# A change to a kernel

A Trainium2 kernel in raw Bass. Each change is traced through the code before it is run; then its result is given, and at the end why.

## The inputs

From the reference program:

~~~python
kernel_name = 'mk_cond_resid_d4_seqx_r2_0e01d8'
~~~

The reference program's inputs, by name, type and shape:

~~~text
x: float32 [128, 128, 512]
itok_B_0_7: int32 [128]
condB_deltat: float32 [128]
itok_B_0_63: int32 [128]
itok_B_0_8: int32 [128]
L0_cond_weight: float32 [8, 512, 512]
L0_cond_bias: float32 [8, 512]
L1_cond_amplitudes: float32 [64]
L1_cond_frequencies: float32 [64]
L2_cond_W: float32 [64, 512, 512]
L2_cond_b: float32 [64, 512]
L3_cond_W1: float32 [10, 512, 128]
L3_cond_b1: float32 [10, 128]
L3_cond_W2: float32 [10, 128, 512]
L3_cond_b2: float32 [10, 512]
L3_cond_gamma: float32 [10, 512]
L3_cond_beta: float32 [10, 512]
~~~

## The kernel

This version passes the check below. Parts that the changes do not touch are left out, as marked.

~~~python
import concourse.bass as bass
from concourse import mybir
from contextlib import ExitStack
fp32 = mybir.dt.float32
fp32r = mybir.dt.float32r
i32 = mybir.dt.int32
ALU = mybir.AluOpType
ACT = mybir.ActivationFunctionType
LN_EPS = 1e-5
PI = 3.14159265358979
PI_BELOW = 3.1415925
TWO_PI = (6.28125, 1.9350051879882812e-3, 3.0199159819388e-7)
ROUND = 12582912.0
def conditioned_residual_stack(
    nc: bass.Bass,
    xT: bass.AP,
    subject: bass.AP,
    category: bass.AP,
    language: bass.AP,
    delta_t: bass.AP,
    W0T: bass.AP,
    b0: bass.AP,
# ... lines 23 to 33 left out
):
    B, P, C, N = xT.shape
    S, D = b0.shape
    K = b2.shape[0]
    L, A = b1T.shape[1], b1T.shape[0]
    SOON, LATER = 8, B // 4
    XB, WB, BB, X3B, OB = 4, 3, 2, 4, 3
    LAST = B - 1
    WD = C * D
    PERIOD, AHEAD = 12, 4
    ctx = ExitStack()
    with ctx:
        def sb(name, shape, dt=fp32):
            return ctx.enter_context(nc.sbuf_tensor(name, shape, dt))
        def pb(name, shape):
            return ctx.enter_context(nc.psum_tensor(name, shape, fp32))
        def sem(name):
            return ctx.enter_context(nc.semaphore(name))
        wup_sb = sb("wup_sb", [A, L * D])
        bup_sb = sb("bup_sb", [P, L * D])
        gamma_sb = sb("gamma_sb", [P, L * D])
        beta_sb = sb("beta_sb", [P, L * D])
        b1_sb = sb("b1_sb", [A, L])
        ident = sb("ident", [P, P])
        signed_swap = sb("signed_swap", [N, N])
        ids = sb("ids", [1, 6 * B], i32)
        cos1 = sb("cos1", [N, B])
        sin1 = sb("sin1", [N, B])
        eps = sb("eps", [N, 1])
        minus_half = sb("minus_half", [N, 1])
        w0_in = sb("w0_in", [P, WD])
        b0_in = sb("b0_in", [P, D])
        w0_hi = sb("w0_hi", [P, WD], fp32r)
        w0_lo = sb("w0_lo", [P, WD], fp32r)
# ... lines 68 to 76 left out
        x1 = sb("x1", [N, D])
# ... lines 78 to 80 left out
        x3 = [sb(f"x3_{i}", [N, D]) for i in range(X3B)]
        x3b = [sb(f"x3b{i}", [N, D]) for i in range(2)]
        x3T = sb("x3T", [P, C * N])
# ... lines 84 to 89 left out
        ps_l0 = pb("ps_l0", [N, D])
        ps_mix = pb("ps_mix", [P, C * N])
        ps_l2 = pb("ps_l2", [N, D])
        ps_x3T = pb("ps_x3T", [P, C * N])
        ps_y = [pb(f"ps_y{i}", [N, D]) for i in range(2)]
        ps_hT = pb("ps_hT", [A, N])
        ps_diag = pb("ps_diag", [N, N])
        stats_cols = sb("stats_cols", [P, 16])
        icols = stats_cols[:, 8:12].bitcast(i32)
        cols = stats_cols[:, 0:5]
        dt_col, amp_col, freq_col = (stats_cols[:, n:n + 1] for n in (5, 6, 7))
        key_col, rank, earlier = (stats_cols[:, n:n + 1] for n in (12, 13, 14))
        irows = x3[0][:, 0:2 * B].bitcast(i32)
        place_row = x3[0][:, 2 * B:3 * B]
        subject_row = x3[0][:, 3 * B:4 * B]
        key_row = x3T[:, 0:B]
        compared = x3T[:, B:2 * B]
        same = x3T[:, 2 * B:3 * B]
        dt_wide = x3T[:, 3 * B:4 * B]
        onehot = hT[:, :]
        reached = mix[:, :]
        ang, turns, angle_sin, angle_cos = (x1[:, n * B:(n + 1) * B] for n in range(4))
        dt_sb, power, sine, cosine = (x3[X3B - 1][:, n * B:(n + 1) * B] for n in range(4))
        subjects_loaded = sem("subjects_loaded")
        small_loaded = sem("small_loaded")
        bup_loaded = sem("bup_loaded")
        wup_loaded = sem("wup_loaded")
        b1_loaded = sem("b1_loaded")
        beta_loaded = sem("beta_loaded")
        gamma_loaded = sem("gamma_loaded")
        w0_loaded = sem("w0_loaded")
# ... lines 121 to 126 left out
        consts_made = sem("consts_made")
        places_made = sem("places_made")
        onehot_made = sem("onehot_made")
        sorted_done = sem("sorted_done")
        ids_made = sem("ids_made")
        dt_made = sem("dt_made")
        power_made = sem("power_made")
        chained = sem("chained")
        angles_reduced = sem("angles_reduced")
        trig_made = sem("trig_made")
        coef_made = sem("coef_made")
        w0_folded = sem("w0_folded")
        w0_hi_made = [sem(f"w0_hi_made{half}") for half in range(2)]
        w0_lo_made = sem("w0_lo_made")
        b0_made = sem("b0_made")
# ... lines 142 to 151 left out
        diag_made = sem("diag_made")
# ... lines 153 to 171 left out
        def sample_of(eng, s):
            return eng.value_load(ids[0:1, bass.ds(s, 1)], min_val=0, max_val=B - 1)
        def subject_of(eng, s):
            return eng.value_load(ids[0:1, bass.ds(B + s, 1)], min_val=0, max_val=S - 1)
        def category_of(eng, s):
            return eng.value_load(ids[0:1, bass.ds(2 * B + s, 1)], min_val=0, max_val=K - 1)
        def language_of(eng, s):
            return eng.value_load(ids[0:1, bass.ds(3 * B + s, 1)], min_val=0, max_val=L - 1)
        def is_first(eng, s):
            return eng.value_load(ids[0:1, bass.ds(4 * B + s, 1)], min_val=0, max_val=1)
        def ordinal_of(eng, s):
            return eng.value_load(ids[0:1, bass.ds(5 * B + s, 1)], min_val=1, max_val=S)
        def diagonal_of(tile):
            return bass.AP(tile[:, :].tensor, 0, [[WD, P], [D + P, C], [1, P]])
        def landed(s, n):
            return 16 * (s // n + 1)
        halves = (slice(0, WD // 2), slice(WD // 2, WD))
        @block.sync
        def _(sp):
# ... lines 191 to 195 left out
            def loads_of(j, s, n):
                return (s - j) * (16 // n) + 16 * (j // n) + 16
            def fetch_w0(sub):
                sp.dma_start(w0_in[:, :], W0T[bass.ds(sub, 1)].rearrange("o p c d -> p (o c d)")).then_inc(w0_loaded, 16)
                sp.dma_start(b0_in[:, :], b0[bass.ds(sub, 1)].rearrange("o d -> (o d)").partition_broadcast(P))\
                    .then_inc(w0_loaded, 16)
            def load_w0(s):
                first, sub, ordinal = is_first(sp, s), subject_of(sp, s), ordinal_of(sp, s)
                with sp.If(first):
                    sp.wait_ge(w0_lo_made, 2 * ordinal)
                    sp.wait_ge(b0_made, ordinal)
                    fetch_w0(sub)
            def load_x(s, k, j):
                if k >= XB:
                    sp.wait_ge(x_lo_made, s - XB + 1)
                sp.dma_start(x_in[j % XB][:, :], xT[bass.ds(sample_of(sp, s), 1)].rearrange("o p c n -> p (o c n)"))\
                    .then_inc(x_loaded[j % XB], 16)
            def load_w2(s, k, j):
                cat = category_of(sp, s) if k > 0 else sp.value_load(icols[0:1, 2:3], min_val=0, max_val=K - 1)
                if k >= WB:
                    sp.wait_ge(w2_lo_made, 2 * s - 2 * WB + 2)
                sp.dma_start(w2_in[j % WB][:, :], W2[bass.ds(cat, 1)].rearrange("o p c d -> p (o c d)"))\
                    .then_inc(w2_loaded[j % WB], 16)
            def load_b2(s, k, j):
                cat = category_of(sp, s) if k > 0 else sp.value_load(icols[0:1, 2:3], min_val=0, max_val=K - 1)
                if k >= BB:
                    sp.wait_ge(x3_made, s - BB + 1)
                sp.dma_start(b2_in[j % BB][:, :], b2[bass.ds(cat, 1)].rearrange("o d -> (o d)").partition_broadcast(P))\
                    .then_inc(b2_loaded[j % BB], 16)
            def load_w1(s, k, j):
                lang = language_of(sp, s) if k > 0 else sp.value_load(icols[0:1, 3:4], min_val=0, max_val=L - 1)
                if k >= 2:
                    sp.wait_ge(hT_done, s - 1)
                sp.dma_start(w1_in[j % 2][:, :], W1[:, bass.ds(lang, 1)].rearrange("p o c a -> p (o c a)"))\
                    .then_inc(w1_loaded[j % 2], 16)
            def store_out(s, j):
                sample = sample_of(sp, s)
                sp.wait_ge(out_made, s + 1)
                sp.dma_start(out[bass.ds(sample, 1)].rearrange("o n d -> n (o d)"), yb[j % OB][:, :])\
                    .then_inc(out_stored[j % OB], 16)
            sp.dma_start(x_in[0][:, :], xT[0:1].rearrange("o p c n -> p (o c n)")).then_inc(x_loaded[0], 16)
            sp.wait_ge(subjects_loaded, 16)
            fetch_w0(sp.value_load(irows[0:1, B:B + 1], min_val=0, max_val=S - 1))
            sp.wait_ge(small_loaded, 16 * 6)
            load_w2(0, 0, 0)
            load_b2(0, 0, 0)
            load_w1(0, 0, 0)
            sp.wait_ge(ids_made, 2)
            load_x(1, 1, 1)
            load_w2(1, 1, 1)
            load_b2(1, 1, 1)
            sp.dma_start(bup_sb[:, :], bup.rearrange("l d -> (l d)").partition_broadcast(P)).then_inc(bup_loaded, 16)
            load_x(2, 2, 2)
            load_w0(1)
            load_w1(1, 1, 1)
            sp.dma_start(wup_sb[:, :], Wup.rearrange("p l d -> p (l d)")).then_inc(wup_loaded, 16)
            load_w2(2, 2, 2)
            sp.dma_start(beta_sb[:, :], beta.rearrange("l d -> (l d)").partition_broadcast(P)).then_inc(beta_loaded, 16)
            load_x(3, 3, 3)
            load_w0(2)
            sp.dma_start(gamma_sb[:, :], gamma.rearrange("l d -> (l d)").partition_broadcast(P))\
                .then_inc(gamma_loaded, 16)
            load_w0(3)
            def step(s, k, j):
                if k < LAST - 2:
                    load_w2(s + 3, k + 3, j + 3)
                if k < LAST - 1:
                    load_b2(s + 2, k + 2, j + 2)
                if k >= 2:
                    store_out(s - 2, j - 2)
                if k < LAST - 3:
                    load_x(s + 4, k + 4, j + 4)
                    load_w0(s + 4)
                if k < LAST - 1:
                    load_w1(s + 2, k + 2, j + 2)
# ... lines 271 to 282 left out
        def _(pool):
            pool.iota(icols[:, 0:1], pattern=[[0, 1]], base=0, channel_multiplier=1).then_inc(places_made, 1)
            pool.iota(irows[:, 0:B], pattern=[[1, B]], base=0, channel_multiplier=0).then_inc(places_made, 1)
            pool.memset(ident[:, :], 0.0).then_inc(zeroed, 1)
# ... lines 287 to 290 left out
            pool.affine_select(out=ident[:, :], in_=ident[:, :], compare_op=ALU.not_equal, fill=1.0,
                               base=0, pattern=[[-1, P]], channel_multiplier=1).then_inc(consts_made, 1)
            pairs = signed_swap[:, :].rearrange("p (f e) -> p e f", e=2)
            pool.affine_select(out=pairs[:, 1], in_=pairs[:, 1], compare_op=ALU.not_equal, fill=1.0,
                               base=0, pattern=[[-2, N // 2]], channel_multiplier=1).then_inc(consts_made, 1)
            pool.affine_select(out=pairs[:, 0], in_=pairs[:, 0], compare_op=ALU.not_equal, fill=-1.0,
                               base=-1, pattern=[[-2, N // 2]], channel_multiplier=1).then_inc(consts_made, 1)
            pool.wait_ge(consts_made, 3)
            def powers(places):
                pool.tensor_tensor(power[:, places], amp_col.broadcast_to([N, places.stop - places.start]),
                                   dt_sb[:, places], ALU.pow).then_inc(power_made, 1)
            def fold_w0(s):
                if s == 0:
                    pool.wait_ge(w0_loaded, 32)
                    pool.tensor_tensor(diagonal_of(w0_in), diagonal_of(w0_in),
                                       ident[:, :].unsqueeze(1).broadcast_to([P, C, P]), ALU.add).then_inc(w0_folded, 1)
                    return
                first = is_first(pool, s)
                with pool.If(first):
                    ordinal = ordinal_of(pool, s)
                    pool.wait_ge(w0_loaded, 32 * ordinal)
                    pool.tensor_tensor(diagonal_of(w0_in), diagonal_of(w0_in),
                                       ident[:, :].unsqueeze(1).broadcast_to([P, C, P]), ALU.add).then_inc(w0_folded, 1)
            def fold_w2(s):
                pool.wait_ge(w2_loaded[s % WB], landed(s, WB))
                pool.tensor_tensor(diagonal_of(w2_in[s % WB]), diagonal_of(w2_in[s % WB]),
                                   ident[:, :].unsqueeze(1).broadcast_to([P, C, P]), ALU.add).then_inc(w2_folded, 1)
            def rest_of_x(s):
                pool.wait_ge(x_hi_made, s + 1)
                pool.tensor_tensor(x_lo[s % 2][:, :], x_in[s % XB][:, :], x_hi[s % 2][:, :].bitcast(fp32),
                                   ALU.subtract).then_inc(x_lo_made, 1)
            def inverse_deviation(s):
                pool.wait_ge(mean_made, s + 1)
                pool.tensor_tensor(var_eps[:, :], mean_var[:, 1:2], eps[:, :], ALU.add).then_inc(var_eps_made, 1)
                if s >= 1:
                    pool.wait_ge(out_made, s)
                pool.wait_ge(var_eps_made, s + 1)
                pool.tensor_tensor(rstd[:, :], var_eps[:, :], minus_half[:, :], ALU.pow).then_inc(rstd_made, 1)
            def add_up_bias(s, lang):
                pool.wait_ge(x3_made, s + 1)
                if s >= 2:
                    pool.wait_ge(y_made, s - 1)
                pool.tensor_tensor(x3b[s % 2][:, :], x3[s % X3B][:, :], bup_sb[:, bass.ds(lang * D, D)], ALU.add)\
                    .then_inc(x3bias_made, 1)
            def add_beta(s, lang):
                pool.wait_ge(x3T_done, s + 1)
                pool.wait_ge(x3bias_made, s + 1)
                pool.tensor_tensor(x3[s % X3B][:, :], x3[s % X3B][:, :], beta_sb[:, bass.ds(lang * D, D)], ALU.add)\
                    .then_inc(x3beta_made, 1)
            rest_of_x(0)
            fold_w0(0)
            pool.wait_ge(dt_made, 1)
            powers(slice(0, SOON))
            fold_w2(0)
            pool.wait_ge(ids_made, 2)
            rest_of_x(1)
            fold_w2(1)
            powers(slice(SOON, LATER))
            fold_w0(1)
            fold_w0(2)
            powers(slice(LATER, B))
            pool.wait_ge(bup_loaded, 16)
            for s in range(B):
                if s >= 2:
                    inverse_deviation(s - 2)
                if s < LAST - 1:
                    pool.wait_ge(w2_lo_made, 2 * s + 2)
                    rest_of_x(s + 2)
                    fold_w2(s + 2)
                lang = language_of(pool, s)
                add_up_bias(s, lang)
                if s == 0:
                    pool.wait_ge(beta_loaded, 16)
                add_beta(s, lang)
                if s < LAST - 2:
                    fold_w0(s + 3)
            inverse_deviation(LAST - 1)
            inverse_deviation(LAST)
        @block.scalar
        def _(act):
            def make_diag(s):
                if s >= 1:
                    act.wait_ge(mix_made, s)
                act.activation(ps_diag[:, :], ident[:, :], ACT.Copy, scale=cos1[:, s:s + 1]).then_inc(diag_made, 1)
            def round_x(s):
                if s >= 2:
                    act.wait_ge(l0_done, s - 1)
                act.wait_ge(x_loaded[s % XB], landed(s, XB))
                act.activation(x_hi[s % 2][:, :], x_in[s % XB][:, :], ACT.Copy).then_inc(x_hi_made, 1)
            def convert_w0():
                for n, half in enumerate(halves):
                    act.activation(w0_hi[:, half], w0_in[:, half], ACT.Copy).then_inc(w0_hi_made[n], 1)
                act.activation(b0_sb[:, :], b0_in[:, :], ACT.Copy).then_inc(b0_made, 1)
            def round_w0(s):
                if s == 0:
                    act.wait_ge(w0_folded, 1)
                    convert_w0()
                    return
                first = is_first(act, s)
                with act.If(first):
                    ordinal = ordinal_of(act, s)
                    act.wait_ge(w0_folded, ordinal)
                    act.wait_ge(l0_done, s)
                    act.wait_ge(x1_made, s)
                    convert_w0()
            def round_w2(s, n):
                if n == 0:
                    act.wait_ge(w2_folded, s + 1)
                    if s >= 1:
                        act.wait_ge(w2_lo_made, 2 * s)
                        act.wait_ge(l2_hi_done, s)
                act.activation(w2_hi[:, halves[n]], w2_in[s % WB][:, halves[n]], ACT.Copy).then_inc(w2_hi_made, 1)
            def round_x2T(s):
                if s >= 1:
                    act.wait_ge(l2_done, s)
                act.wait_ge(mix_done, s + 1)
                act.activation(x2T_hi[:, :], ps_mix[:, :], ACT.Copy).then_inc(x2T_hi_made, 1)
            def relu_hT(s, lang):
                if s >= 1:
                    act.wait_ge(up_done, s)
                act.wait_ge(hT_done, s + 1)
                act.activation(hT[:, :], ps_hT[:, :], ACT.Relu, bias=b1_sb[:, bass.ds(lang, 1)]).then_inc(hT_made, 1)
            def copy_x3T(s):
                if s >= 1:
                    act.wait_ge(hT_done, s)
                act.wait_ge(x3T_done, s + 1)
                act.activation(x3T[:, :], ps_x3T[:, :], ACT.Copy).then_inc(x3T_made, 1)
            act.dma_start(icols[:, 1:2], subject.rearrange("a b -> b a")).then_inc(small_loaded, 16)
            act.dma_start(dt_col, delta_t.rearrange("a b -> b a")).then_inc(small_loaded, 16)
            act.dma_start(amp_col, amp_tok).then_inc(small_loaded, 16)
            act.dma_start(freq_col, freq_tok).then_inc(small_loaded, 16)
            act.dma_start(b1_sb[:, :], b1T).then_inc(b1_loaded, 16)
            round_x(0)
            round_w0(0)
            act.wait_ge(angles_reduced, 1)
            act.activation(sine, angle_sin, ACT.Sin).then_inc(trig_made, 1)
            act.wait_ge(angles_reduced, 2)
            act.activation(cosine, angle_cos, ACT.Sin).then_inc(trig_made, 1)
            act.wait_ge(coef_made, 2)
            act.wait_ge(consts_made, 3)
            make_diag(0)
            round_w2(0, 0)
# ... lines 433 to 436 left out
            make_diag(1)
            act.wait_ge(b1_loaded, 16)
            for s in range(B):
                if s >= 1:
                    relu_hT(s - 1, language_of(act, s - 1))
                if s < LAST - 1:
                    round_x(s + 2)
                    if s == X3B - 1:
                        act.wait_ge(coef_made, 4)
                    make_diag(s + 2)
                if s < LAST:
                    round_w2(s + 1, 0)
                    round_w2(s + 1, 1)
                copy_x3T(s)
                if s < LAST - 1:
                    round_w0(s + 2)
                if s < LAST:
                    round_x2T(s + 1)
            relu_hT(LAST, language_of(act, LAST))
        @block.vector
        def _(dve):
            chain = [0]
            def link(ins):
                chain[0] += 1
                ins.then_inc(chained, 1)
                dve.wait_ge(chained, chain[0])
            dve.wait_ge(subjects_loaded, 16)
            dve.wait_ge(small_loaded, 16 * 6)
            dve.wait_ge(places_made, 2)
            link(dve.tensor_copy(cols[:, 0:4], icols[:, :]))
            link(dve.tensor_copy(place_row, irows[:, 0:B]))
            link(dve.tensor_copy(subject_row, irows[:, B:2 * B]))
            link(dve.scalar_tensor_tensor(out=key_row, in0=subject_row, scalar=float(B), in1=place_row,
                                          op0=ALU.mult, op1=ALU.add))
            link(dve.scalar_tensor_tensor(out=key_col, in0=cols[:, 1:2], scalar=float(B), in1=cols[:, 0:1],
                                          op0=ALU.mult, op1=ALU.add))
            link(dve.tensor_scalar(same, subject_row, subject_row[:, 0:1], None, ALU.is_equal))
            link(dve.scalar_tensor_tensor(out=key_row, in0=same, scalar=-float(S * B), in1=key_row,
                                          op0=ALU.mult, op1=ALU.add))
            link(dve.tensor_scalar(earlier, cols[:, 1:2], subject_row[:, 0:1], None, ALU.is_equal))
            link(dve.scalar_tensor_tensor(out=key_col, in0=earlier, scalar=-float(S * B), in1=key_col,
                                          op0=ALU.mult, op1=ALU.add))
            link(dve.tensor_scalar(compared, key_row, key_col, None, ALU.is_lt))
            link(dve.tensor_reduce(rank, compared, mybir.AxisListType.X, ALU.add))
            dve.tensor_scalar(onehot, place_row, rank, None, ALU.is_equal).then_inc(onehot_made, 1)
            dve.tensor_copy(dt_wide, dt_col.broadcast_to([P, P])).then_inc(onehot_made, 1)
            dve.tensor_scalar(reached, place_row, rank, None, ALU.is_ge).then_inc(onehot_made, 1)
            link(dve.tensor_scalar(compared, place_row, cols[:, 0:1], None, ALU.is_lt))
            link(dve.tensor_scalar(same, subject_row, cols[:, 1:2], None, ALU.is_equal))
            link(dve.tensor_tensor(same, same, compared, ALU.mult))
            link(dve.tensor_reduce(earlier, same, mybir.AxisListType.X, ALU.add))
            dve.tensor_scalar(cols[:, 4:5], earlier, 0.0, None, ALU.is_equal).then_inc(onehot_made, 1)
            dve.wait_ge(sorted_done, 1)
            dve.tensor_copy(ids[:, 0:4 * B], ps_l0[0:1, :]).then_inc(ids_made, 1)
            dve.tensor_copy(ids[:, 4 * B:6 * B], ps_l2[0:1, 0:2 * B]).then_inc(ids_made, 1)
            dve.tensor_copy(dt_sb, ps_mix[:, 0:B]).then_inc(dt_made, 1)
            dve.wait_ge(dt_made, 1)
            link(dve.tensor_scalar(ang, dt_sb, freq_col, None, ALU.mult))
            for red, shift in ((angle_sin, 0.0), (angle_cos, 0.25)):
                link(dve.tensor_scalar(turns, ang, 0.5 / PI, shift, ALU.mult, ALU.add))
                link(dve.tensor_scalar(turns, turns, ROUND, None, ALU.add))
# ... lines 498 to 502 left out
                                                  op0=ALU.mult, op1=ALU.add))
                link(dve.tensor_scalar(red, red, shift * 2 * PI, None, ALU.add))
                dve.tensor_scalar(red, red, PI_BELOW, -PI_BELOW, ALU.min, ALU.max).then_inc(angles_reduced, 1)
            def coefficients(places):
                dve.tensor_tensor(sin1[:, places], power[:, places], sine[:, places], ALU.mult).then_inc(coef_made, 1)
                link(dve.tensor_tensor(cosine[:, places], power[:, places], cosine[:, places], ALU.mult))
                dve.tensor_scalar(cos1[:, places], cosine[:, places], 1.0, None, ALU.add).then_inc(coef_made, 1)
            dve.wait_ge(power_made, 1)
            dve.wait_ge(trig_made, 2)
            coefficients(slice(0, SOON))
            dve.wait_ge(coef_made, 2)
            dve.wait_ge(consts_made, 3)
            def make_mix(s):
                if s >= 1:
                    dve.wait_ge(mix_done, s)
                dve.wait_ge(diag_made, s + 1)
                dve.scalar_tensor_tensor(out=mix[:, :], in0=signed_swap[:, :], scalar=sin1[:, s:s + 1],
                                         in1=ps_diag[:, :], op0=ALU.mult, op1=ALU.add).then_inc(mix_made, 1)
            def split_w0(ordinal):
                for n, half in enumerate(halves):
                    dve.wait_ge(w0_hi_made[n], ordinal)
                    dve.tensor_tensor(w0_lo[:, half], w0_in[:, half], w0_hi[:, half].bitcast(fp32),
                                      ALU.subtract).then_inc(w0_lo_made, 1)
            def rest_of_w0(s):
                if s == 0:
                    split_w0(1)
                    return
                first = is_first(dve, s)
                with dve.If(first):
                    ordinal = ordinal_of(dve, s)
                    dve.wait_ge(l0_done, s)
                    split_w0(ordinal)
            def rest_of_w2(s, n):
                half = halves[n]
                if s >= 1 and n == 0:
                    dve.wait_ge(l2_done, s)
                dve.wait_ge(w2_hi_made, 2 * s + n + 1)
                dve.tensor_tensor(w2_lo[:, half], w2_in[s % WB][:, half], w2_hi[:, half].bitcast(fp32),
                                  ALU.subtract).then_inc(w2_lo_made, 1)
            def finish_l0(s):
                if s >= 1:
                    dve.wait_ge(mix_done, s)
                dve.wait_ge(l0_done, s + 1)
                dve.tensor_tensor(x1[:, :], ps_l0[:, :], b0_sb[:, :], ALU.add).then_inc(x1_made, 1)
            def rest_of_x2T(s):
                if s >= 1:
                    dve.wait_ge(l2_done, s)
                dve.wait_ge(x2T_hi_made, s + 1)
                dve.tensor_tensor(x2T_lo[:, :], ps_mix[:, :], x2T_hi[:, :].bitcast(fp32), ALU.subtract)\
                    .then_inc(x2T_lo_made, 1)
            def finish_l2(s):
                dve.wait_ge(b2_loaded[s % BB], landed(s, BB))
                dve.wait_ge(l2_done, s + 1)
                dve.tensor_tensor(x3[s % X3B][:, :], ps_l2[:, :], b2_in[s % BB][:, :], ALU.add).then_inc(x3_made, 1)
            def statistics(s):
                y = ps_y[s % 2]
                dve.wait_ge(x3bias_made, s + 1)
                dve.wait_ge(up_done, s + 1)
                dve.tensor_tensor(y[:, :], y[:, :], x3b[s % 2][:, :], ALU.add).then_inc(y_made, 1)
                dve.wait_ge(y_made, s + 1)
                dve.bn_stats(stats[:, :], y[:, :]).then_inc(stats_made, 1)
                dve.wait_ge(stats_made, s + 1)
                dve.bn_aggr(mean_var[:, :], stats[:, :]).then_inc(mean_made, 1)
            def centre(s):
                lang = language_of(dve, s)
                y = ps_y[s % 2]
                dve.wait_ge(mean_made, s + 1)
                dve.scalar_tensor_tensor(out=y[:, :], in0=y[:, :], scalar=mean_var[:, 0:1],
                                         in1=gamma_sb[:, bass.ds(lang * D, D)],
                                         op0=ALU.subtract, op1=ALU.mult).then_inc(scaled_made, 1)
            def finish_norm(s):
                if s >= OB:
                    dve.wait_ge(out_stored[s % OB], landed(s, OB) - 16)
                dve.wait_ge(x3beta_made, s + 1)
                dve.wait_ge(scaled_made, s + 1)
                dve.wait_ge(rstd_made, s + 1)
                dve.scalar_tensor_tensor(out=yb[s % OB][:, :], in0=ps_y[s % 2][:, :], scalar=rstd[:, 0:1],
                                         in1=x3[s % X3B][:, :], op0=ALU.mult, op1=ALU.add).then_inc(out_made, 1)
            make_mix(0)
            rest_of_w0(0)
            finish_l0(0)
            rest_of_w0(1)
            for s in range(B):
                rest_of_x2T(s)
                rest_of_w2(s, 0)
                rest_of_w2(s, 1)
                if s < LAST:
                    make_mix(s + 1)
                if s == 2:
                    dve.wait_ge(gamma_loaded, 16)
                if s >= 2:
                    centre(s - 2)
                finish_l2(s)
                if s >= 2:
                    finish_norm(s - 2)
                if s < LAST:
                    finish_l0(s + 1)
                if s == X3B - 2:
                    dve.wait_ge(power_made, 3)
                    coefficients(slice(SOON, B))
                    dve.wait_ge(coef_made, 4)
                if s >= 1:
                    statistics(s - 1)
                if s < LAST - 1:
                    rest_of_w0(s + 2)
            centre(LAST - 1)
            finish_norm(LAST - 1)
            statistics(LAST)
            centre(LAST)
            finish_norm(LAST)
        @block.tensor
        def _(pe):
            pe.wait_ge(onehot_made, 4)
            for n in range(4):
                pe.matmul(ps_l0[0:1, n * B:(n + 1) * B], cols[:, n:n + 1], onehot, start=True, stop=True)
            pe.matmul(ps_l2[0:1, 0:B], cols[:, 4:5], onehot, start=True, stop=True)
            pe.matmul(ps_l2[0:1, B:2 * B], cols[:, 4:5], reached, start=True, stop=True)
            pe.matmul(ps_mix[:, 0:B], dt_wide, onehot, start=True, stop=True).then_inc(sorted_done, 1)
            pe.wait_ge(ids_made, 2)
            def l0_front(s, ordinal):
                pe.wait_ge(w0_hi_made[0], ordinal)
                pe.wait_ge(w0_hi_made[1], ordinal)
                if s >= 1:
                    pe.wait_ge(x1_made, s)
                pe.wait_ge(x_hi_made, s + 1)
                for c in range(C):
                    pe.matmul(ps_l0[:, :], x_hi[s % 2][:, c * N:(c + 1) * N], w0_hi[:, c * D:(c + 1) * D],
                              start=(c == 0), stop=False)
                pe.wait_ge(x_lo_made, s + 1)
                for c in range(C // 2):
                    pe.matmul(ps_l0[:, :], x_lo[s % 2][:, c * N:(c + 1) * N], w0_hi[:, c * D:(c + 1) * D],
                              start=False, stop=False)
            def l0_back(s, ordinal):
                for c in range(C // 2, C):
                    pe.matmul(ps_l0[:, :], x_lo[s % 2][:, c * N:(c + 1) * N], w0_hi[:, c * D:(c + 1) * D],
                              start=False, stop=False)
                pe.wait_ge(b0_made, ordinal + 1)
                pe.wait_ge(w0_lo_made, 2 * ordinal + 2)
                for c in range(C):
                    mm = pe.matmul(ps_l0[:, :], x_hi[s % 2][:, c * N:(c + 1) * N], w0_lo[:, c * D:(c + 1) * D],
                                   start=False, stop=(c == C - 1))
                mm.then_inc(l0_done, 1)
            def rotate(s):
                if s >= 1:
                    pe.wait_ge(x2T_lo_made, s)
                pe.wait_ge(mix_made, s + 1)
                pe.wait_ge(x1_made, s + 1)
                for c in range(C):
                    mm = pe.matmul(ps_mix[:, c * N:(c + 1) * N], x1[:, c * P:(c + 1) * P], mix[:, :],
                                   start=True, stop=True)
                mm.then_inc(mix_done, 1)
            def l2(s):
                if s >= 1:
                    pe.wait_ge(x3_made, s)
                pe.wait_ge(w2_hi_made, 2 * s + 2)
                pe.wait_ge(x2T_hi_made, s + 1)
                for c in range(C):
                    pe.matmul(ps_l2[:, :], x2T_hi[:, c * N:(c + 1) * N], w2_hi[:, c * D:(c + 1) * D],
                              start=(c == 0), stop=False)
                pe.wait_ge(x2T_lo_made, s + 1)
                for c in range(C):
                    mm = pe.matmul(ps_l2[:, :], x2T_lo[:, c * N:(c + 1) * N], w2_hi[:, c * D:(c + 1) * D],
                                   start=False, stop=False)
                mm.then_inc(l2_hi_done, 1)
                for c in range(C):
                    if c in (0, C // 2):
                        pe.wait_ge(w2_lo_made, 2 * s + 1 + c // (C // 2))
                    mm = pe.matmul(ps_l2[:, :], x2T_hi[:, c * N:(c + 1) * N], w2_lo[:, c * D:(c + 1) * D],
                                   start=False, stop=(c == C - 1))
                mm.then_inc(l2_done, 1)
            def transpose_x3(s):
                if s >= 1:
                    pe.wait_ge(x3T_made, s)
                pe.wait_ge(x3_made, s + 1)
                for c in range(C):
                    mm = pe.transpose(ps_x3T[:, c * N:(c + 1) * N], x3[s % X3B][:, c * P:(c + 1) * P], ident[:, :])
                mm.then_inc(x3T_done, 1)
            def down(s):
                pe.wait_ge(w1_loaded[s % 2], landed(s, 2))
                if s >= 1:
                    pe.wait_ge(hT_made, s)
                pe.wait_ge(x3T_made, s + 1)
                for c in range(C):
                    mm = pe.matmul(ps_hT[:, :], w1_in[s % 2][:, c * A:(c + 1) * A], x3T[:, c * N:(c + 1) * N],
                                   start=(c == 0), stop=(c == C - 1))
                mm.then_inc(hT_done, 1)
            def up(s, lang):
                if s >= 2:
                    pe.wait_ge(out_made, s - 1)
                pe.wait_ge(hT_made, s + 1)
                pe.matmul(ps_y[s % 2][:, :], hT[:, :], wup_sb[:, bass.ds(lang * D, D)], start=True, stop=True)\
                    .then_inc(up_done, 1)
            pe.wait_ge(dt_made, 1)
            pe.wait_ge(consts_made, 3)
            l0_front(0, 1)
            l0_back(0, 1)
            rotate(0)
            for s in range(B):
                if s < LAST:
                    ordinal = ordinal_of(pe, s + 1)
                    l0_front(s + 1, ordinal)
                l2(s)
                lang_before = language_of(pe, s - 1) if s >= 1 else None
                if s < LAST:
                    l0_back(s + 1, ordinal)
                transpose_x3(s)
                if s == 1:
                    pe.wait_ge(wup_loaded, 16)
                if s >= 1:
                    up(s - 1, lang_before)
# ... lines 713 to 716 left out
def kernel(**inputs):
# ... lines 718 to 723 left out
    B, N, D = x.shape
    P = 128
    C = D // P
    def feature_major(w):
        n, _, cols = w.shape
        return w.reshape(n, C, P, cols).transpose(0, 2, 1, 3)
# ... lines 730 to 751 left out
    for name in arrays:
        arrays[name] = _np.ascontiguousarray(arrays[name])
        args.append(nc.dram_tensor(name, arrays[name].shape, _mybir.dt.from_np(arrays[name].dtype),
                                   kind="ExternalInput").ap())
    args.append(nc.dram_tensor("out", (B, N, D), fp32, kind="ExternalOutput").ap())
# ... lines 757 to 760 left out
~~~

## The check

Each version is built for the chip and then run in the instruction-level simulator with its race detector on. The run must end, and the outputs must be finite and agree with the reference within bounds. A version can fail by a data race, a semaphore race, a deadlock, NaN or inf, wrong values, a read of memory that it has not written, or a refusal by the build. The simulator fills memory that was never written with NaN and refuses most reads of bytes that still belong to an earlier tile.

## Change 1, to the kernel above

~~~diff
--- before.py
+++ after.py
@@ -36,7 +36,6 @@
     S, D = b0.shape
     K = b2.shape[0]
     L, A = b1T.shape[1], b1T.shape[0]
-    SOON, LATER = 8, B // 4
     XB, WB, BB, X3B, OB = 4, 3, 2, 4, 3
     LAST = B - 1
     WD = C * D
@@ -97,7 +96,7 @@
         stats_cols = sb("stats_cols", [P, 16])
         icols = stats_cols[:, 8:12].bitcast(i32)
         cols = stats_cols[:, 0:5]
-        dt_col, amp_col, freq_col = (stats_cols[:, n:n + 1] for n in (5, 6, 7))
+        dt_col = stats_cols[:, 5:6]
         key_col, rank, earlier = (stats_cols[:, n:n + 1] for n in (12, 13, 14))
         irows = x3[0][:, 0:2 * B].bitcast(i32)
         place_row = x3[0][:, 2 * B:3 * B]
@@ -105,11 +104,12 @@
         key_row = x3T[:, 0:B]
         compared = x3T[:, B:2 * B]
         same = x3T[:, 2 * B:3 * B]
-        dt_wide = x3T[:, 3 * B:4 * B]
         onehot = hT[:, :]
         reached = mix[:, :]
-        ang, turns, angle_sin, angle_cos = (x1[:, n * B:(n + 1) * B] for n in range(4))
-        dt_sb, power, sine, cosine = (x3[X3B - 1][:, n * B:(n + 1) * B] for n in range(4))
+        F = N // 2
+        amp_row, freq_row, sin_of, cos_of = (x3[1][:, n * N:(n + 1) * N] for n in range(4))
+        ang, turns, angle_sin, angle_cos = (x1[:, n * F:(n + 1) * F] for n in range(4))
+        power, sine, cosine = (x3[2][:, n * F:(n + 1) * F] for n in range(3))
         subjects_loaded = sem("subjects_loaded")
         small_loaded = sem("small_loaded")
         bup_loaded = sem("bup_loaded")
@@ -129,7 +129,8 @@
         onehot_made = sem("onehot_made")
         sorted_done = sem("sorted_done")
         ids_made = sem("ids_made")
-        dt_made = sem("dt_made")
+        coef_wide = sem("coef_wide")
+        coef_sorted = sem("coef_sorted")
         power_made = sem("power_made")
         chained = sem("chained")
         angles_reduced = sem("angles_reduced")
@@ -244,17 +245,12 @@
             load_x(1, 1, 1)
             load_w2(1, 1, 1)
             load_b2(1, 1, 1)
-            sp.dma_start(bup_sb[:, :], bup.rearrange("l d -> (l d)").partition_broadcast(P)).then_inc(bup_loaded, 16)
+            load_w1(1, 1, 1)
             load_x(2, 2, 2)
             load_w0(1)
-            load_w1(1, 1, 1)
-            sp.dma_start(wup_sb[:, :], Wup.rearrange("p l d -> p (l d)")).then_inc(wup_loaded, 16)
             load_w2(2, 2, 2)
-            sp.dma_start(beta_sb[:, :], beta.rearrange("l d -> (l d)").partition_broadcast(P)).then_inc(beta_loaded, 16)
             load_x(3, 3, 3)
             load_w0(2)
-            sp.dma_start(gamma_sb[:, :], gamma.rearrange("l d -> (l d)").partition_broadcast(P))\
-                .then_inc(gamma_loaded, 16)
             load_w0(3)
             def step(s, k, j):
                 if k < LAST - 2:
@@ -297,8 +293,9 @@
                                base=-1, pattern=[[-2, N // 2]], channel_multiplier=1).then_inc(consts_made, 1)
             pool.wait_ge(consts_made, 3)
             def powers(places):
-                pool.tensor_tensor(power[:, places], amp_col.broadcast_to([N, places.stop - places.start]),
-                                   dt_sb[:, places], ALU.pow).then_inc(power_made, 1)
+                n = places.stop - places.start
+                pool.tensor_tensor(power[:, places], amp_row[:, 2 * places.start:2 * places.stop:2],
+                                   dt_col.broadcast_to([P, n]), ALU.pow).then_inc(power_made, 1)
             def fold_w0(s):
                 if s == 0:
                     pool.wait_ge(w0_loaded, 32)
@@ -337,19 +334,19 @@
                 pool.wait_ge(x3bias_made, s + 1)
                 pool.tensor_tensor(x3[s % X3B][:, :], x3[s % X3B][:, :], beta_sb[:, bass.ds(lang * D, D)], ALU.add)\
                     .then_inc(x3beta_made, 1)
+            pool.wait_ge(small_loaded, 16 * 6)
+            powers(slice(0, F // 2))
             rest_of_x(0)
             fold_w0(0)
-            pool.wait_ge(dt_made, 1)
-            powers(slice(0, SOON))
+            powers(slice(F // 2, F))
             fold_w2(0)
             pool.wait_ge(ids_made, 2)
             rest_of_x(1)
             fold_w2(1)
-            powers(slice(SOON, LATER))
             fold_w0(1)
             fold_w0(2)
-            powers(slice(LATER, B))
             pool.wait_ge(bup_loaded, 16)
+            lang = None
             for s in range(B):
                 if s >= 2:
                     inverse_deviation(s - 2)
@@ -357,17 +354,26 @@
                     pool.wait_ge(w2_lo_made, 2 * s + 2)
                     rest_of_x(s + 2)
                     fold_w2(s + 2)
-                lang = language_of(pool, s)
+                lang_before, lang = lang, language_of(pool, s)
                 add_up_bias(s, lang)
-                if s == 0:
+                if s == 1:
                     pool.wait_ge(beta_loaded, 16)
-                add_beta(s, lang)
+                if s >= 1:
+                    add_beta(s - 1, lang_before)
                 if s < LAST - 2:
                     fold_w0(s + 3)
+            add_beta(LAST, lang)
             inverse_deviation(LAST - 1)
             inverse_deviation(LAST)
         @block.scalar
         def _(act):
+            act.dma_start(dt_col, delta_t.rearrange("a b -> b a")).then_inc(small_loaded, 16)
+            act.dma_start(amp_row, amp_tok.rearrange("n o -> (n o)").partition_broadcast(P)).then_inc(small_loaded, 16)
+            act.dma_start(freq_row, freq_tok.rearrange("n o -> (n o)").partition_broadcast(P)).then_inc(small_loaded, 16)
+            act.dma_start(icols[:, 1:2], subject.rearrange("a b -> b a")).then_inc(small_loaded, 16)
+            act.dma_start(b1_sb[:, :], b1T).then_inc(b1_loaded, 16)
+            def table(rows_dram):
+                return rows_dram.rearrange("l d -> (l d)").partition_broadcast(P)
             def make_diag(s):
                 if s >= 1:
                     act.wait_ge(mix_made, s)
@@ -415,17 +421,19 @@
                     act.wait_ge(hT_done, s)
                 act.wait_ge(x3T_done, s + 1)
                 act.activation(x3T[:, :], ps_x3T[:, :], ACT.Copy).then_inc(x3T_made, 1)
-            act.dma_start(icols[:, 1:2], subject.rearrange("a b -> b a")).then_inc(small_loaded, 16)
-            act.dma_start(dt_col, delta_t.rearrange("a b -> b a")).then_inc(small_loaded, 16)
-            act.dma_start(amp_col, amp_tok).then_inc(small_loaded, 16)
-            act.dma_start(freq_col, freq_tok).then_inc(small_loaded, 16)
-            act.dma_start(b1_sb[:, :], b1T).then_inc(b1_loaded, 16)
             round_x(0)
+            act.wait_ge(w0_loaded, 32)
+            act.dma_start(bup_sb[:, :], table(bup)).then_inc(bup_loaded, 16)
+            act.dma_start(wup_sb[:, :], Wup.rearrange("p l d -> p (l d)")).then_inc(wup_loaded, 16)
             round_w0(0)
+            act.dma_start(beta_sb[:, :], table(beta)).then_inc(beta_loaded, 16)
+            act.dma_start(gamma_sb[:, :], table(gamma)).then_inc(gamma_loaded, 16)
             act.wait_ge(angles_reduced, 1)
             act.activation(sine, angle_sin, ACT.Sin).then_inc(trig_made, 1)
             act.wait_ge(angles_reduced, 2)
             act.activation(cosine, angle_cos, ACT.Sin).then_inc(trig_made, 1)
+            act.wait_ge(coef_sorted, 1)
+            act.activation(sin1[:, :], ps_mix[:, 0:B], ACT.Copy).then_inc(coef_made, 1)
             act.wait_ge(coef_made, 2)
             act.wait_ge(consts_made, 3)
             make_diag(0)
@@ -441,15 +449,13 @@
                     relu_hT(s - 1, language_of(act, s - 1))
                 if s < LAST - 1:
                     round_x(s + 2)
-                    if s == X3B - 1:
-                        act.wait_ge(coef_made, 4)
                     make_diag(s + 2)
                 if s < LAST:
                     round_w2(s + 1, 0)
                     round_w2(s + 1, 1)
-                copy_x3T(s)
                 if s < LAST - 1:
                     round_w0(s + 2)
+                copy_x3T(s)
                 if s < LAST:
                     round_x2T(s + 1)
             relu_hT(LAST, language_of(act, LAST))
@@ -468,10 +474,10 @@
             link(dve.tensor_copy(subject_row, irows[:, B:2 * B]))
             link(dve.scalar_tensor_tensor(out=key_row, in0=subject_row, scalar=float(B), in1=place_row,
                                           op0=ALU.mult, op1=ALU.add))
-            link(dve.scalar_tensor_tensor(out=key_col, in0=cols[:, 1:2], scalar=float(B), in1=cols[:, 0:1],
-                                          op0=ALU.mult, op1=ALU.add))
             link(dve.tensor_scalar(same, subject_row, subject_row[:, 0:1], None, ALU.is_equal))
             link(dve.scalar_tensor_tensor(out=key_row, in0=same, scalar=-float(S * B), in1=key_row,
+                                          op0=ALU.mult, op1=ALU.add))
+            link(dve.scalar_tensor_tensor(out=key_col, in0=cols[:, 1:2], scalar=float(B), in1=cols[:, 0:1],
                                           op0=ALU.mult, op1=ALU.add))
             link(dve.tensor_scalar(earlier, cols[:, 1:2], subject_row[:, 0:1], None, ALU.is_equal))
             link(dve.scalar_tensor_tensor(out=key_col, in0=earlier, scalar=-float(S * B), in1=key_col,
@@ -479,19 +485,13 @@
             link(dve.tensor_scalar(compared, key_row, key_col, None, ALU.is_lt))
             link(dve.tensor_reduce(rank, compared, mybir.AxisListType.X, ALU.add))
             dve.tensor_scalar(onehot, place_row, rank, None, ALU.is_equal).then_inc(onehot_made, 1)
-            dve.tensor_copy(dt_wide, dt_col.broadcast_to([P, P])).then_inc(onehot_made, 1)
             dve.tensor_scalar(reached, place_row, rank, None, ALU.is_ge).then_inc(onehot_made, 1)
             link(dve.tensor_scalar(compared, place_row, cols[:, 0:1], None, ALU.is_lt))
             link(dve.tensor_scalar(same, subject_row, cols[:, 1:2], None, ALU.is_equal))
             link(dve.tensor_tensor(same, same, compared, ALU.mult))
             link(dve.tensor_reduce(earlier, same, mybir.AxisListType.X, ALU.add))
             dve.tensor_scalar(cols[:, 4:5], earlier, 0.0, None, ALU.is_equal).then_inc(onehot_made, 1)
-            dve.wait_ge(sorted_done, 1)
-            dve.tensor_copy(ids[:, 0:4 * B], ps_l0[0:1, :]).then_inc(ids_made, 1)
-            dve.tensor_copy(ids[:, 4 * B:6 * B], ps_l2[0:1, 0:2 * B]).then_inc(ids_made, 1)
-            dve.tensor_copy(dt_sb, ps_mix[:, 0:B]).then_inc(dt_made, 1)
-            dve.wait_ge(dt_made, 1)
-            link(dve.tensor_scalar(ang, dt_sb, freq_col, None, ALU.mult))
+            link(dve.tensor_scalar(ang, freq_row[:, ::2], dt_col, None, ALU.mult))
             for red, shift in ((angle_sin, 0.0), (angle_cos, 0.25)):
                 link(dve.tensor_scalar(turns, ang, 0.5 / PI, shift, ALU.mult, ALU.add))
                 link(dve.tensor_scalar(turns, turns, ROUND, None, ALU.add))
@@ -503,35 +503,34 @@
                                                   op0=ALU.mult, op1=ALU.add))
                 link(dve.tensor_scalar(red, red, shift * 2 * PI, None, ALU.add))
                 dve.tensor_scalar(red, red, PI_BELOW, -PI_BELOW, ALU.min, ALU.max).then_inc(angles_reduced, 1)
-            def coefficients(places):
-                dve.tensor_tensor(sin1[:, places], power[:, places], sine[:, places], ALU.mult).then_inc(coef_made, 1)
-                link(dve.tensor_tensor(cosine[:, places], power[:, places], cosine[:, places], ALU.mult))
-                dve.tensor_scalar(cos1[:, places], cosine[:, places], 1.0, None, ALU.add).then_inc(coef_made, 1)
-            dve.wait_ge(power_made, 1)
-            dve.wait_ge(trig_made, 2)
-            coefficients(slice(0, SOON))
-            dve.wait_ge(coef_made, 2)
+            dve.wait_ge(sorted_done, 1)
+            dve.tensor_copy(ids[:, 0:4 * B], ps_x3T[0:1, :]).then_inc(ids_made, 1)
+            dve.tensor_copy(ids[:, 4 * B:6 * B], ps_l2[0:1, 0:2 * B]).then_inc(ids_made, 1)
             dve.wait_ge(consts_made, 3)
+            def coefficients():
+                dve.wait_ge(power_made, 2)
+                dve.wait_ge(trig_made, 2)
+                for wide, trig in ((sin_of, sine), (cos_of, cosine)):
+                    dve.tensor_tensor(wide.rearrange("p (f e) -> p f e", e=2),
+                                      power.unsqueeze(2).broadcast_to([P, F, 2]),
+                                      trig.unsqueeze(2).broadcast_to([P, F, 2]), ALU.mult).then_inc(coef_wide, 1)
             def make_mix(s):
                 if s >= 1:
                     dve.wait_ge(mix_done, s)
                 dve.wait_ge(diag_made, s + 1)
                 dve.scalar_tensor_tensor(out=mix[:, :], in0=signed_swap[:, :], scalar=sin1[:, s:s + 1],
                                          in1=ps_diag[:, :], op0=ALU.mult, op1=ALU.add).then_inc(mix_made, 1)
-            def split_w0(ordinal):
-                for n, half in enumerate(halves):
-                    dve.wait_ge(w0_hi_made[n], ordinal)
-                    dve.tensor_tensor(w0_lo[:, half], w0_in[:, half], w0_hi[:, half].bitcast(fp32),
-                                      ALU.subtract).then_inc(w0_lo_made, 1)
-            def rest_of_w0(s):
-                if s == 0:
-                    split_w0(1)
-                    return
-                first = is_first(dve, s)
+            def split_w0(n, ordinal):
+                half = halves[n]
+                dve.wait_ge(w0_hi_made[n], ordinal)
+                dve.tensor_tensor(w0_lo[:, half], w0_in[:, half], w0_hi[:, half].bitcast(fp32),
+                                  ALU.subtract).then_inc(w0_lo_made, 1)
+            def rest_of_w0(s, first):
                 with dve.If(first):
                     ordinal = ordinal_of(dve, s)
                     dve.wait_ge(l0_done, s)
-                    split_w0(ordinal)
+                    split_w0(0, ordinal)
+                    split_w0(1, ordinal)
             def rest_of_w2(s, n):
                 half = halves[n]
                 if s >= 1 and n == 0:
@@ -578,16 +577,22 @@
                 dve.wait_ge(rstd_made, s + 1)
                 dve.scalar_tensor_tensor(out=yb[s % OB][:, :], in0=ps_y[s % 2][:, :], scalar=rstd[:, 0:1],
                                          in1=x3[s % X3B][:, :], op0=ALU.mult, op1=ALU.add).then_inc(out_made, 1)
+            split_w0(0, 1)
+            coefficients()
+            split_w0(1, 1)
+            dve.wait_ge(coef_sorted, 1)
+            dve.tensor_scalar(cos1[:, :], ps_hT[:, :], 1.0, None, ALU.add).then_inc(coef_made, 1)
+            dve.wait_ge(coef_made, 2)
             make_mix(0)
-            rest_of_w0(0)
             finish_l0(0)
-            rest_of_w0(1)
+            rest_of_w0(1, is_first(dve, 1))
             for s in range(B):
                 rest_of_x2T(s)
                 rest_of_w2(s, 0)
                 rest_of_w2(s, 1)
                 if s < LAST:
                     make_mix(s + 1)
+                first = is_first(dve, s + 2) if s < LAST - 1 else None
                 if s == 2:
                     dve.wait_ge(gamma_loaded, 16)
                 if s >= 2:
@@ -597,14 +602,10 @@
                     finish_norm(s - 2)
                 if s < LAST:
                     finish_l0(s + 1)
-                if s == X3B - 2:
-                    dve.wait_ge(power_made, 3)
-                    coefficients(slice(SOON, B))
-                    dve.wait_ge(coef_made, 4)
                 if s >= 1:
                     statistics(s - 1)
                 if s < LAST - 1:
-                    rest_of_w0(s + 2)
+                    rest_of_w0(s + 2, first)
             centre(LAST - 1)
             finish_norm(LAST - 1)
             statistics(LAST)
@@ -612,16 +613,21 @@
             finish_norm(LAST)
         @block.tensor
         def _(pe):
-            pe.wait_ge(onehot_made, 4)
+            pe.wait_ge(onehot_made, 3)
             for n in range(4):
-                pe.matmul(ps_l0[0:1, n * B:(n + 1) * B], cols[:, n:n + 1], onehot, start=True, stop=True)
+                pe.matmul(ps_x3T[0:1, n * B:(n + 1) * B], cols[:, n:n + 1], onehot, start=True, stop=True)
             pe.matmul(ps_l2[0:1, 0:B], cols[:, 4:5], onehot, start=True, stop=True)
-            pe.matmul(ps_l2[0:1, B:2 * B], cols[:, 4:5], reached, start=True, stop=True)
-            pe.matmul(ps_mix[:, 0:B], dt_wide, onehot, start=True, stop=True).then_inc(sorted_done, 1)
-            pe.wait_ge(ids_made, 2)
-            def l0_front(s, ordinal):
-                pe.wait_ge(w0_hi_made[0], ordinal)
-                pe.wait_ge(w0_hi_made[1], ordinal)
+            pe.matmul(ps_l2[0:1, B:2 * B], cols[:, 4:5], reached, start=True, stop=True).then_inc(sorted_done, 1)
+            def sort_coefficients():
+                pe.wait_ge(coef_wide, 2)
+                pe.matmul(ps_mix[:, 0:B], sin_of, onehot, start=True, stop=True)
+                pe.matmul(ps_hT[:, :], cos_of, onehot, start=True, stop=True).then_inc(coef_sorted, 1)
+            def l0_front(s):
+                if s == 0:
+                    pe.wait_ge(w0_hi_made[0], 1)
+                    pe.wait_ge(w0_hi_made[1], 1)
+                if s == 1:
+                    pe.wait_ge(diag_made, 2)
                 if s >= 1:
                     pe.wait_ge(x1_made, s)
                 pe.wait_ge(x_hi_made, s + 1)
@@ -632,12 +638,13 @@
                 for c in range(C // 2):
                     pe.matmul(ps_l0[:, :], x_lo[s % 2][:, c * N:(c + 1) * N], w0_hi[:, c * D:(c + 1) * D],
                               start=False, stop=False)
-            def l0_back(s, ordinal):
+            def l0_back(s):
                 for c in range(C // 2, C):
                     pe.matmul(ps_l0[:, :], x_lo[s % 2][:, c * N:(c + 1) * N], w0_hi[:, c * D:(c + 1) * D],
                               start=False, stop=False)
-                pe.wait_ge(b0_made, ordinal + 1)
-                pe.wait_ge(w0_lo_made, 2 * ordinal + 2)
+                if s == 0:
+                    pe.wait_ge(b0_made, 2)
+                    pe.wait_ge(w0_lo_made, 4)
                 for c in range(C):
                     mm = pe.matmul(ps_l0[:, :], x_hi[s % 2][:, c * N:(c + 1) * N], w0_lo[:, c * D:(c + 1) * D],
                                    start=False, stop=(c == C - 1))
@@ -692,19 +699,19 @@
                 pe.wait_ge(hT_made, s + 1)
                 pe.matmul(ps_y[s % 2][:, :], hT[:, :], wup_sb[:, bass.ds(lang * D, D)], start=True, stop=True)\
                     .then_inc(up_done, 1)
-            pe.wait_ge(dt_made, 1)
-            pe.wait_ge(consts_made, 3)
-            l0_front(0, 1)
-            l0_back(0, 1)
+            l0_front(0)
+            sort_coefficients()
+            l0_back(0)
+            pe.wait_ge(coef_made, 2)
             rotate(0)
+            pe.wait_ge(ids_made, 2)
             for s in range(B):
-                if s < LAST:
-                    ordinal = ordinal_of(pe, s + 1)
-                    l0_front(s + 1, ordinal)
-                l2(s)
                 lang_before = language_of(pe, s - 1) if s >= 1 else None
                 if s < LAST:
-                    l0_back(s + 1, ordinal)
+                    l0_front(s + 1)
+                l2(s)
+                if s < LAST:
+                    l0_back(s + 1)
                 transpose_x3(s)
                 if s == 1:
                     pe.wait_ge(wup_loaded, 16)
~~~

### Trace

1. The hunks in order.
 - `SOON, LATER` go. `amp_col`, `freq_col`, `dt_wide` and `dt_sb` go.
 - `amp_row, freq_row, sin_of, cos_of` now lie in `x3[1]`, `ang..angle_cos` in `x1` with width F, and `power, sine, cosine` in `x3[2]`.
 - `dt_made` goes; `coef_wide` and `coef_sorted` come in.
 - SP: `load_w1(1)` moves earlier, and the four table loads leave for ACT.
 - Pool: `powers` uses rows, runs twice, and waits for `small_loaded`. `add_beta` lags one sample.
 - ACT: small loads come first, then table loads, then `sin1` from `ps_mix`. `round_w0(s + 2)` now precedes `copy_x3T(s)`.
 - DVE: the sort result comes from `ps_x3T`, coefficients are made once, `split_w0` is split by half, and `first` is loaded early.
 - PE: the sort goes to `ps_x3T` and `ps_l2`, `sort_coefficients` is added, and the `w0_hi_made`, `w0_lo_made` and `b0_made` waits vanish for s >= 1.

2. Shapes. `ids[:, 0:4 * B]` was copied from `ps_l0[0:1, :]`, so D = 4B. `ident` and `signed_swap` both serve 128 partitions, and C = D/128 with 4N columns in one bank, so N = B = 128, D = 512, C = 4, F = 64. Four N-wide rows fill `x3[1]` exactly (512). The `x1` views use 256 columns and the `x3[2]` views 192. `ps_x3T[0:1, 0:512]` is one bank.

3. Counts. ACT still issues four increments of `small_loaded` (dt, amp, freq, subject), so 96 is unchanged. `onehot_made` gets onehot, reached and `cols[:, 4:5]`, giving 3, as PE waits. `power_made` gets 2, `trig_made` 2, `coef_wide` 2, and `coef_made` 2 (ACT's `sin1`, DVE's `cos1`). Each wait asks for the full total, so no mixed count can satisfy one early.

4. `l0_back(0)` waits `b0_made` 2 and `w0_lo_made` 4, yet the first conversion gives 1 and 2. Is this a hang? The old call `l0_back(0, 1)` waited for `ordinal + 1` = 2 and `2 * ordinal + 2` = 4 as well, while the next conversion needs `l0_done` 1. `load_w0` likewise waits `2 * ordinal` = 4 before fetching ordinal 2. All three agree only with a starting increment of 1 and 2 in the left-out lines, which the change does not touch. The new numbers are the same.

5. Values. Old: `ang[n, place] = dt * freq`, with dt sorted. New: partition = sample, `ang[b, f] = freq[2f] * dt[b]`, doubled over e into [b, 2f+e]. The product `sin_of.T @ onehot` gives [token, place], the layout of `sin1`. The plus 1 is applied afterwards to `cos1`. This needs frequency and amplitude equal within a token pair. The host lines that build them are left out; the pairwise `signed_swap` fits such a rotation. Not decidable further.

6. Operands. Pool reads SBUF only, `amp_row[:, 0:64:2]` (32 columns) against `dt_col` broadcast to 32. The second call takes 64:128:2. DVE writes `sin_of` as [P,64,2] with both inputs at [P,64,2]. DVE and ACT read PSUM with one PSUM input each. The matmul operands are fp32 on both sides. Legal.

7. Lifetimes. Does writing `sin_of` or `cos_of` touch `amp_row` or `freq_row`? They are disjoint columns. `finish_l2(1)` overwrites `x3[1]` on DVE after its `coef_sorted` wait, which PE raises after reading both. `x3[2]` is rewritten by `finish_l2(2)`, after its readers on DVE. `x1` is rewritten by `finish_l0(0)` after `trig_made` 2. `onehot` in `hT` is rewritten by `relu_hT(0)`, behind `hT_done`, later on PE. `reached` in `mix` is rewritten by `make_mix(0)`, after `coef_sorted`.

8. PSUM. `ps_mix` is read by ACT and `ps_hT` by DVE; PE waits `coef_made` 2 before `rotate(0)`. `ps_l2` and `ps_x3T` are read by DVE into `ids`; PE waits `ids_made` 2 before the loop's `l2(0)` and `transpose_x3(0)`. `ps_l0` is no longer used by the sort, so `l0_front(0)` may run before `ids_made`. Other-bank matmuls between front and back do not clear its bits: the Trainium skill's PSUM page limits the zero region to the bank written.

9. Who orders the ids reads on DVE, with `dt_made` gone? The ids copies precede both `coef_wide` increments on the FIFO DVE; PE waits 2, raises `coef_sorted`, and DVE waits for it before `is_first(dve, 1)`. The old `dt_made` wait had the same form. For ACT, `coef_made` 2 includes DVE's `cos1`, later than the ids copies. Pool, SP and PE wait `ids_made` 2.

10. Startup cycle? DVE: angles, `sorted_done`, ids, `split_w0(0, 1)`, then power and trig. ACT's trig needs only angles and `round_w0(0)`, whose fold needs Pool, which needs loads. Pool's second `powers` follows `fold_w0(0)`. PE: `l0_front(0)` needs `x_lo_made` 1, then `coef_wide` 2, then `w0_lo_made` 4 from DVE's second split, which needs nothing from PE but `sorted_done`, raised before `l0_front(0)`. ACT's `sin1` needs `coef_sorted`. `make_diag(0)`, `make_mix(0)` and `rotate(0)` follow. No cycle.

11. `l0_front(s + 1)` reads `w0_hi` with no `w0_hi_made` wait. What orders ACT's `round_w0(s + 1)`? It is issued in ACT trip s-1, now before `copy_x3T(s - 1)`. PE's `down(s - 1)` waits `x3T_made` s. Its call sits in the left-out tail of the loop, but its own `hT_done` is needed by `relu_hT(s - 1)` and `up(s - 1)`, so it precedes trip s's `up`; the tail of trip s-1 is the natural place. The Trainium skill's TensorE page says ACT is strict FIFO, so the copy's completion follows the conversion. Example s = 5: `x3T_made` 5 comes after `round_w0(6)`, read by `l0_front(6)`.

12. For s+1 = 1 the new line is `diag_made` 2. `make_diag(1)` follows left-out lines 433 to 436, where `round_w0(1)` must be, since the loop starts at `round_w0(2)`. So it covers `w0_hi` and `b0_sb`. It waits `mix_made` 1, already reachable after `rotate(0)`'s inputs.

13. `w0_lo` for `l0_back(s + 1)`: DVE's `rest_of_w0(s + 1)` ends trip s-1 (or stands before the loop for 1). `l2(s)` waits `x2T_lo_made` s+1 and `w2_lo_made` 2s+2, both from later DVE instructions, and `l0_back` follows it, as before. `b0_sb` is ordered through step 11, then `l0_done`, then `finish_l0`. Last trip: `l0_front(127)` in trip 126 is covered by `round_w0(127)` in ACT trip 125.

14. Does ACT's new order hang? `round_w0(s + 2)` waits `l0_done` s+2 and `x1_made` s+2. PE gives the first before `transpose_x3(s)`; DVE gives the second after `finish_l2(s)` and `finish_norm(s - 2)`. The latter needs `up(s - 2)` (PE trip s-1), `rstd` (Pool start of trip s), and `x3beta_made` s-1, from Pool trip s-1. None needs `copy_x3T(s)`.

15. Delayed `add_beta(s - 1)`: it waits `x3T_done` s and `x3bias_made` s, and writes `x3[(s-1)%4]`. `finish_norm(s - 1)` in DVE trip s+1 waits `x3beta_made` s. The last one is `add_beta(LAST, lang)` before the final deviations. Consecutive firsts: Pool at `fold_w0(s + 3)` can stand until the end of DVE trip s, which needs only beta of s-2, already given. SP's load there also depends on DVE trip s and, through `b0_made`, on ACT trip s.

16. Removed waits: PE's `consts_made` is covered through DVE's `consts_made` wait and `mix_made`. `bup`, `wup`, `beta` and `gamma` keep their 16-count waits before first use; beta's moved to s == 1, where it is first read.

17. Weighing: no fault found. The riskiest access is `w0_hi` in `l0_front(s + 1)`, closed by `copy_x3T` after `round_w0` with `down`'s `x3T_made` wait, and by `diag_made` 2 for sample 1. Remaining doubt lies in the left-out lines and the pairwise equality of the token tables. The forecast is a pass.

Verdict before the run: it passes the check (chance of passing: 85 in 100).

### Result

The version passed the check. It also gave the right result on a Trainium2 chip.

## Why change 1 passed

A near version failed with a data race:

~~~text
PsumBankConflict: PSUM bank conflict (core 0): Activation READ(ps_mix) and the earlier DVE READ(ps_mix) both use PSUM bank 1, partitions 0-31, and nothing orders them: the earlier instruction is DVE instruction #42 and engine Activation is only synchronized with DVE instructions through #40.
Prior Instruction I-18240 : DVE TensorScalarPtr wait:S[coef_sorted]>=1 out=[dt.float32@cos1_set:[[128, 128], [1, 128]]] in=[dt.float32@ps_mix_set+128:[[512, 128], [1, 128]], 1] op0=AluOpType.add reverse0=False op1=AluOpType.bypass reverse1=False apply_transpose=False is_tensor_scalar_addr=False is_scalar_tensor_tensor=False is_tensor_tensor_scan=False negate_second_output=False  update:S[coef_made]++1
[cut]
~~~

From that version to this one:

~~~diff
--- before.py
+++ after.py
@@ -582,5 +582,5 @@
             split_w0(1, 1)
             dve.wait_ge(coef_sorted, 1)
-            dve.tensor_scalar(cos1[:, :], ps_mix[:, B:2 * B], 1.0, None, ALU.add).then_inc(coef_made, 1)
+            dve.tensor_scalar(cos1[:, :], ps_hT[:, :], 1.0, None, ALU.add).then_inc(coef_made, 1)
             dve.wait_ge(coef_made, 2)
             make_mix(0)
@@ -622,5 +622,5 @@
                 pe.wait_ge(coef_wide, 2)
                 pe.matmul(ps_mix[:, 0:B], sin_of, onehot, start=True, stop=True)
-                pe.matmul(ps_mix[:, B:2 * B], cos_of, onehot, start=True, stop=True).then_inc(coef_sorted, 1)
+                pe.matmul(ps_hT[:, :], cos_of, onehot, start=True, stop=True).then_inc(coef_sorted, 1)
             def l0_front(s):
                 if s == 0:
~~~

The easiest place to break is the pair of reads that `coef_sorted` releases together. ACT runs `act.activation(sin1[:, :], ps_mix[:, 0:B], ACT.Copy)`, and DVE runs the `cos1` copy. Both wait only for `coef_sorted` 1, and neither waits for the other.

The passing version sends the cosine product to `ps_hT[:, :]`, and DVE reads it there. A `ps_mix` row is 512 floats in the message, 2 KiB, a whole bank, so `ps_hT` must lie in another.

The near version put it in `ps_mix[:, B:2 * B]`. The message names that pair: DVE READ with `in=[dt.float32@ps_mix_set+128` and Activation READ, both in bank 1, partitions 0-31. DVE is at instruction #42, while Activation is synchronized only through #40. Disjoint columns do not help.

The deciding rule is in the message and in the Trainium skill's PSUM page: two engines' accesses to one bank and quadrant need an order, reads against reads included. That page measured ScalarE-read with VectorE-read raising the collision. The near version on a chip: not run.

Reuse is closed too. `pe.wait_ge(coef_made, 2)` holds PE until both copies are done, before `rotate(0)` rewrites `ps_mix` and `down(0)` rewrites `ps_hT`. `act.wait_ge(coef_made, 2)` holds back `make_diag(0)`.

The trace in hindsight. The forecast was right. Step 8 came nearest: it noted that `ps_mix` is read by ACT and `ps_hT` by DVE, and closed their reuse with `coef_made` 2. It did not ask whether the two concurrent reads share a bank, which is what the near version fails on, and step 17 ranked `w0_hi` as the riskiest access instead. Steps 4, 11 and 12 rested on left-out lines (the starting increments, the call of `down`, and `round_w0(1)`), and step 5 on the unseen host preparation. The pass supports those readings for the inputs run; it does not show the left-out lines.

To carry over. When a change lets one semaphore release an ACT read and a DVE read of PSUM, check that the two operands lie in different banks (or quadrants), or that a wait orders them; disjoint columns of one bank are not enough, even for two reads.
